# A change to a kernel

A Trainium2 kernel in Tile. Each change is traced through the code before it is run; then its result is given, and at the end why.

## The inputs

From the reference program:

~~~python
kernel_name = 'mk_seq_preln_d4_jaxref_r8_3be235'
~~~

The reference program's inputs, by name, type and shape:

~~~text
L0_attn_x: float32 [2, 1024, 128]
L0_attn_ln_g: float32 [128]
L0_attn_ln_b: float32 [128]
L0_attn_W_in: float32 [128, 512]
L0_attn_conv_w: float32 [256, 4]
L0_attn_conv_b: float32 [256]
L0_attn_W_xp: float32 [256, 40]
L0_attn_W_dt: float32 [8, 256]
L0_attn_b_dt: float32 [256]
L0_attn_A_log: float32 [256, 16]
L0_attn_D_param: float32 [256]
L0_attn_W_out: float32 [256, 128]
L0_attn_res_scale: float32 [1]
L0_ffn_wg: float32 [32, 128]
L0_ffn_w1: float32 [32, 128, 128]
L0_ffn_w2: float32 [32, 128, 128]
L0_ffn_w3: float32 [32, 128, 128]
L0_ffn_sw1: float32 [128, 128]
L0_ffn_sw2: float32 [128, 128]
L0_ffn_sw3: float32 [128, 128]
L1_attn_wq: float32 [128, 128]
L1_attn_w_down: float32 [128, 64]
L1_attn_wk_up: float32 [64, 128]
L1_attn_wv_up: float32 [64, 128]
L1_attn_wo: float32 [128, 128]
L1_ffn_router_w: float32 [128, 8]
L1_ffn_router_b: float32 [8]
L1_ffn_w1: float32 [8, 128, 512]
L1_ffn_b1: float32 [8, 512]
L1_ffn_w2: float32 [8, 512, 128]
L1_ffn_b2: float32 [8, 128]
L1_ffn_ow1: float32 [128, 512]
L1_ffn_ob1: float32 [512]
L1_ffn_ow2: float32 [512, 128]
L1_ffn_ob2: float32 [128]
L2_attn_Wq: float32 [128, 128]
L2_attn_Wk: float32 [128, 128]
L2_attn_Wv: float32 [128, 128]
L2_attn_Wo: float32 [128, 128]
L2_ffn_weight: float32 [128, 128]
L2_ffn_alpha: float32 [1]
L2_ffn_bias: float32 [128]
L3_attn_qkv_w: float32 [128, 384]
L3_attn_qkv_b: float32 [384]
L3_attn_qn_scale: float32 [8]
L3_attn_qn_bias: float32 [8]
L3_attn_kn_scale: float32 [8]
L3_attn_kn_bias: float32 [8]
L3_attn_ttt_gate: float32 [128, 512]
L3_attn_ttt_val: float32 [128, 512]
L3_attn_ttt_proj: float32 [512, 128]
L3_attn_proj_w: float32 [128, 128]
L3_attn_proj_b: float32 [128]
L3_ffn_router_w: float32 [7, 128]
L3_ffn_w_gate: float32 [7, 128, 512]
L3_ffn_w_up: float32 [7, 128, 512]
L3_ffn_w_down: float32 [7, 512, 128]
L3_ffn_sw_gate: float32 [1, 128, 512]
L3_ffn_sw_up: float32 [1, 128, 512]
L3_ffn_sw_down: float32 [1, 512, 128]
~~~

## The kernel

This version passes the check below. Parts that the changes do not touch are left out, as marked.

~~~python
from contextlib import ExitStack
import numpy as np
import concourse.bass as bass
import concourse.tile as tile
from concourse import mybir
from concourse.ap import dram_disjoint_views
F32 = mybir.dt.float32
BF16 = mybir.dt.bfloat16
I32 = mybir.dt.int32
AF = mybir.ActivationFunctionType
ALU = mybir.AluOpType
AX = mybir.AxisListType
# ... lines 13 to 15 left out
N = 2048
NT = N // P
D = 128
# ... lines 19 to 42 left out
def _constants():
    r = np.arange(P)
    parts = {}
    parts["ident"] = np.eye(P)
    parts["upper"] = (r[:, None] < r[None, :]).astype(np.float32)
    c = np.arange(192)
    for name, q, k in (("bandq", r[:, None], c[None, :] - 64), ("bandk", c[None, :], r[:, None])):
        parts[name] = np.where((k <= q) & (k >= q - 63), 0.0, NEG)
    page = np.arange(4)
    for name in ("rowq", "rowk"):
        parts[name] = np.zeros((P, P))
    parts["rowk"][0:3] = 1.0
    parts["rowq"][3:7] = (r[:, None] // 32 == page).T
    parts["rowk"][3:7] = np.where(r[:, None] // 32 > page, NEG, 0.0).T
    inv = 1.0 / 10000.0 ** (np.arange(0, 8, 2, dtype=np.float32) / 8)
    ang = np.outer(np.arange(L, dtype=np.float32), inv).astype(np.float32)
    parts["cos"] = np.tile(np.repeat(np.cos(ang).T, 2, 0), (16, 1))
    parts["sin"] = np.tile(np.repeat(np.sin(ang).T, 2, 0) * np.tile([-1.0, 1.0], 4)[:, None], (16, 1))
    parts["slot0"] = np.broadcast_to(np.arange(32) * 320 + 1, (P, 32))
    parts["slot1"] = np.broadcast_to(np.arange(8) * 160 + 1, (P, 8))
    parts["own"] = r[:, None] + 1 + P * np.arange(80)
    parts["tok"] = r[:, None] + P * np.arange(NT)
    parts["thr"] = np.broadcast_to(P * np.arange(NT), (P, NT))
    parts["plane"] = np.broadcast_to(N * np.arange(4) - 16 * N, (P, 4))
    parts["tile"] = np.broadcast_to(np.arange(38), (P, 38))
    return np.ascontiguousarray(
        np.concatenate([parts[n].astype(np.float32) for n, _ in _CONST_COLS], 1)
# ... lines 70 to 88 left out
class Route:
    E, CAP, K, HB = 32, 320, 4, NT // 2
    W = D + 2 * K + 1
    def __init__(self, net, pool, keep, h):
        self.net, self.nc, self.pool, self.h = net, net.nc, pool, h
        self.xf = keep.tile([P, self.HB, self.W], F32, tag="xf", name="xf")
        self.xfT = keep.tile([P, self.HB * P], F32, tag="xfT", name="xfT")
        self.idx = keep.tile([P, self.HB, self.K], I32, tag="idx", name="idx")
# ... lines 97 to 106 left out
        self.nc.gpsimd.tensor_copy(self.xf[:, :, self.W - 1 : self.W], net.tok[:, s].unsqueeze(2))
# ... lines 108 to 126 left out
    def apply(self, x):
# ... lines 128 to 132 left out
        for i in range(self.HB):
            src, out = self.half(x)[:, i, :], self.xf[:, i, 0:D]
# ... lines 135 to 138 left out
    def turn(self, t, g):
        for j in range(4):
            self.net.tr(t[:, j * P : (j + 1) * P], self.xf[:, 4 * g + j, 0:D])
        self.net.evac(self.xfT[:, g * CH : (g + 1) * CH], t)
    def logits(self, t):
        nc, E, HB = self.nc, self.E, self.HB
        lg = t[:, 0 : HB * E].rearrange("p (n e) -> p n e", n=HB)
        for i in range(HB):
            self.net.mm(lg[:, i, :], self.xfT[:, i * P : (i + 1) * P], self.wgT)
        sco, mx = self.sco, self.mx = self.tile("sco", E), self.tile("mx")
        nc.vector.tensor_reduce(mx, lg, AX.X, ALU.max)
        nc.vector.tensor_tensor(sco, lg, mx.unsqueeze(2).to_broadcast([P, HB, E]), ALU.subtract)
    def scores(self):
        self.nc.scalar.activation(self.sco, self.sco, AF.Exp)
    def choose(self):
        nc, net, E, HB = self.nc, self.net, self.E, self.HB
        sco, mx, full = self.sco, self.mx, [P, HB, E]
        nc.vector.tensor_reduce(mx, sco, AX.X, ALU.add)
        nc.vector.reciprocal(mx, mx)
        nc.vector.tensor_tensor(sco, sco, mx.unsqueeze(2).to_broadcast(full), ALU.mult)
        gm, ke, mk = self.tile("gm", 8), self.tile("ke", E), self.tile("mk", E)
        nc.vector.tensor_reduce(gm, sco.rearrange("p n (g e) -> p n g e", g=8), AX.X, ALU.max)
        kg, _ = net.topk_mask(gm, 4, 8, self.seg8, self.pool, "g")
        nc.vector.tensor_copy(
            ke.rearrange("p n (g e) -> p n g e", g=8), kg.unsqueeze(3).to_broadcast([P, HB, 8, 4])
        )
        nc.vector.tensor_tensor(mk, sco, ke, ALU.mult)
        nc.vector.scalar_tensor_tensor(mk, ke, -1.0, mk, ALU.add, ALU.add)
        self.sel, _ = net.topk_mask(mk, self.K, E, self.seg32, self.pool, "e")
    def count(self, t):
        n = self.HB * self.E
        sf = self.sel.rearrange("p n e -> p (n e)")
        self.net.mm(t[:, 0:n], self.net.upper, sf)
        self.net.mm(t[:, n:], self.net.ones, sf)
        c = self.pool.tile([P, 2, self.HB, self.E], F32, tag="cnt", name="cnt")
        self.nc.scalar.copy(c.rearrange("p k n e -> p (k n e)"), t)
        self.inc, self.tot = c[:, 0], c[:, 1]
    def place(self):
        nc, net, E, HB, K, CAP, xf, sco, sel = (
            self.nc, self.net, self.E, self.HB, self.K, self.CAP, self.xf, self.sco, self.sel,
        )
        full, four = [P, HB, E], [P, HB, K, E]
        pos, kp, v8 = self.tile("pos", E), self.tile("mk", E), self.tile("v8", 8)
        if self.h:
            nc.vector.tensor_copy(pos[:, 0, :], self.carry)
        else:
            nc.vector.memset(pos[:, 0, :], 0.0)
        for i in range(1, HB):
            nc.vector.tensor_tensor(pos[:, i, :], pos[:, i - 1, :], self.tot[:, i - 1, :], ALU.add)
        if self.h == 0:
            nc.vector.tensor_tensor(self.carry, pos[:, HB - 1, :], self.tot[:, HB - 1, :], ALU.add)
        nc.vector.tensor_tensor(pos, pos, self.inc, ALU.add)
        nc.vector.scalar_tensor_tensor(kp, pos, float(CAP), sel, ALU.is_lt, ALU.mult)
        nc.vector.tensor_tensor(pos, pos, net.slot0.unsqueeze(1).to_broadcast(full), ALU.add)
        nc.vector.tensor_tensor(pos, pos, kp, ALU.mult)
        for i in range(HB):
            nc.vector.max(v8[:, i, :], pos[:, i, :])
        v = xf[:, :, D : D + K]
        nc.vector.tensor_copy(v, v8[:, :, 0:K])
        f = self.tile("slf", K)
        nc.vector.tensor_scalar(f, v, 0.0, float(E * CAP + 1), ALU.is_equal, ALU.mult)
        nc.vector.scalar_tensor_tensor(f, v, -1.0, f, ALU.add, ALU.add)
        nc.vector.tensor_copy(self.idx, f)
        wt, ws, hit = self.tile("ke", E), self.tile("ws"), self.tile("hit", K, E)
        nc.vector.tensor_tensor(wt, sco, sel, ALU.mult)
        nc.vector.tensor_reduce(ws, wt, AX.X, ALU.add)
        nc.vector.tensor_scalar_add(ws, ws, 1e-9)
        nc.vector.reciprocal(ws, ws)
        nc.vector.tensor_tensor(wt, wt, ws.unsqueeze(2).to_broadcast(full), ALU.mult)
        nc.vector.tensor_tensor(hit, pos.unsqueeze(2).to_broadcast(four), v.unsqueeze(3).to_broadcast(four), ALU.is_equal)
# ... lines 209 to 214 stand in the diff
                    out=ins[(self.h * self.HB + i) * self.K + k],
                    out_offset=bass.IndirectOffsetOnAxis(ap=self.idx[:, i, k : k + 1], axis=0),
                    in_=self.xf[:, i, :],
                    in_offset=None,
                    bounds_check=self.E * self.CAP - 1,
                    oob_is_err=False,
                )
class Net:
    def __init__(self, ctx, tc, a, out):
        self.ctx, self.tc, self.nc, self.a, self.out = ctx, tc, tc.nc, a, out
        self.turn = 0
    def pool(self, ctx, name, bufs=1, **kw):
        return ctx.enter_context(self.tc.tile_pool(name=name, bufs=bufs, **kw))
    def psum(self, ctx, name, bufs=1):
        return self.pool(ctx, name, bufs, space=PSUM)
    def evac(self, out, in_):
        self.turn ^= 1
        if self.turn:
            self.nc.vector.tensor_copy(out, in_)
        else:
            self.nc.scalar.copy(out, in_)
    def mm(self, out, lhsT, rhs, start=True, stop=True):
        self.nc.tensor.matmul(out, lhsT, rhs, start=start, stop=stop)
    def tr(self, out, in_):
        n = in_.shape[0]
        self.nc.tensor.transpose(out, in_, self.ident[:n, :n])
    def row(self, pool, src, width, tag):
        t = pool.tile([P, width], F32, tag=tag, name=tag)
        self.nc.sync.dma_start(t, src.partition_broadcast(P))
        return t
    def ln_tiles(self, pool, tag):
        return (
            pool.tile([P, NT, 6], F32, tag=tag + "st", name=tag + "st"),
            pool.tile([P, NT, 2], F32, tag=tag + "mv", name=tag + "mv"),
            pool.tile([P, 2, NT], F32, tag=tag + "rs", name=tag + "rs"),
        )
    def ln_group(self, x, out, tiles, g):
        self.ln_stats(x, tiles, g)
        self.ln_apply(x, out, tiles, g)
    def ln_stats(self, x, tiles, g):
        nc = self.nc
        st, mv, rstd = tiles
        s = slice(4 * g, 4 * g + 4)
        for i in range(4 * g, 4 * g + 4):
            nc.vector.bn_stats(st[:, i, :], x[:, i, :])
            nc.vector.bn_aggr(mv[:, i, :], st[:, i, :])
        r = rstd[:, 0, s]
        nc.vector.tensor_scalar_add(r, mv[:, s, 1], EPS)
        nc.scalar.activation(r, r, AF.Sqrt)
    def ln_apply(self, x, out, tiles, g):
        nc = self.nc
        st, mv, rstd = tiles
        s = slice(4 * g, 4 * g + 4)
        r, m = rstd[:, 0, s], rstd[:, 1, s]
        nc.vector.reciprocal(r, r)
        nc.vector.scalar_tensor_tensor(m, mv[:, s, 0], -1.0, r, ALU.mult, ALU.mult)
        for i in range(4 * g, 4 * g + 4):
            if i % 2:
                nc.vector.tensor_scalar(
                    out[:, i, :], x[:, i, :], mv[:, i, 0:1], rstd[:, 0, i : i + 1],
                    ALU.subtract, ALU.mult,
                )
            else:
                nc.scalar.activation(
# ... lines 279 to 302 left out
        NT = vals.shape[1]
# ... lines 304 to 354 left out
        for g in range(4):
            nc.sync.dma_start(self.x[:, 4 * g : 4 * g + 4, :], xv[:, 4 * g : 4 * g + 4, :])
        tab = self.tab = c.tile([P, TAB], F32, tag="tab", name="tab")
        at = 0
        for n, w in _CONST_COLS[:-2]:
            setattr(self, n, tab[:, at : at + w])
            at += w
        self.eye = c.tile([P, P], BF16, tag="eye", name="eye")
        self.ones = c.tile([P, P], F32, tag="ones", name="ones")
        nc.gpsimd.memset(self.ones, 1.0)
        self.zeros = c.tile([P, 2, D], F32, tag="zeros", name="zeros")
        nc.gpsimd.memset(self.zeros, 0.0)
        self.nought = c.tile([48, 256], BF16, tag="nought", name="nought")
        nc.gpsimd.memset(self.nought, 0.0)
        self.wbig = self.pool(self.ctx, "wbig")
        self.dram = self.pool(self.ctx, "dram", space=DRAM)
        self.none = self.dram.tile([3, 4 * L], BF16, name="none", tag="none")
    def tables(self):
        self.nc.sync.dma_start(self.tab, self.a["consts"][:, 0:TAB])
        self.nc.vector.tensor_copy(self.eye, self.ident)
    def rows(self):
        self.xe0 = self.dram.tile([32 * 320, 137], F32, name="xe0", tag="xe0")
        self.oe0 = self.dram.tile([4 * N + 1, D], F32, name="oe0", tag="oe0")
        self.xe1 = self.dram.tile([8 * 160, D], F32, name="xe1", tag="xe1")
        self.oe1 = self.dram.tile([8 * 160 + 1, D], F32, name="oe1", tag="oe1")
        self.xe3 = self.dram.tile([38 * P, 133], F32, name="xe3", tag="xe3")
        self.oe3 = self.dram.tile([2 * N + 1, D], F32, name="oe3", tag="oe3")
    def zero_rows(self, zero, t, parts):
        nc = self.nc
        n, w = t.shape
        m = n // P // max(parts, 1)
        v = t[0 : n // P * P, :].rearrange("(p m) d -> p m d", p=P)
        for k in range(parts):
            nc.sync.dma_start(v[:, k * m : (k + 1) * m, :], zero[:, 0:w].unsqueeze(1).to_broadcast([P, m, w]))
        if n % P:
            nc.sync.dma_start(t[n - 1 : n, :], zero[0:1, 0:w])
    def big(self):
        return self.wbig.tile([P, 12288], F32, tag="wbig", name="wbig")
    def load_mamba(self, ctx):
        nc, a = self.nc, self.a
        keep = self.pool(ctx, "m_keep", side="right")
        first = ExitStack()
        early = self.pool(first, "m_early", side="right")
        ln = early.tile([P, 2], F32, tag="ln", name="ln")
        for n, name in enumerate(("ln_g", "ln_b")):
            nc.sync.dma_start(ln[:, n : n + 1], a["L0_attn_" + name].unsqueeze(1))
        self.tables()
        w_in = early.tile([P, 512], F32, tag="w_in", name="w_in")
        nc.sync.dma_start(w_in, a["L0_attn_W_in"])
        conv = early.tile([P, 4], F32, tag="conv", name="conv")
        nc.sync.dma_start(conv, a["L0_attn_conv_w"][P : 2 * P])
        vecs = keep.tile([P, 3, 2], F32, tag="vecs", name="vecs")
        nc.sync.dma_start(vecs[:, 0, :], a["L0_attn_conv_b"].rearrange("(h p) -> p h", p=P))
        taps = early.tile([P, P, 4], F32, tag="taps", name="taps")
        nc.sync.dma_start(taps, a["L0_attn_conv_w"][0:P].partition_broadcast(P))
        w_xp = early.tile([P, 2, 40], F32, tag="w_xp", name="w_xp")
        nc.sync.dma_start(w_xp, a["L0_attn_W_xp"].rearrange("(h p) r -> p h r", p=P))
        w_dt = early.tile([8, 256], F32, tag="w_dt", name="w_dt")
        nc.sync.dma_start(w_dt, a["L0_attn_W_dt"])
        for n, name in ((1, "b_dt"), (2, "D_param")):
            nc.sync.dma_start(vecs[:, n, :], a["L0_attn_" + name].rearrange("(h p) -> p h", p=P))
        am = keep.tile([P, 2, 16], F32, tag="am", name="am")
        nc.sync.dma_start(am, a["L0_attn_A_log"].rearrange("(h p) n -> p h n", p=P))
        w_out = keep.tile([P, 2, D], F32, tag="w_out", name="w_out")
        nc.sync.dma_start(w_out, a["L0_attn_W_out"].rearrange("(h p) d -> p h d", p=P))
# ... lines 420 to 426 stand in the diff
        G = L // CH
        w_u = early.tile([P, 4, P], F32, tag="w_u", name="w_u")
        nc.gpsimd.tensor_tensor(
            w_u, taps.rearrange("p e k -> p k e"), w_in[:, 0:P].unsqueeze(1).to_broadcast([P, 4, P]), ALU.mult
        )
        w_cb = early.tile([P, 2, 48], F32, tag="w_cb", name="w_cb")
        nc.gpsimd.memset(w_cb, 0.0)
        nc.gpsimd.tensor_copy(w_cb[:, :, 0:NS], w_xp[:, :, 24:40])
        nc.gpsimd.tensor_copy(w_cb[:, :, 32:48], w_xp[:, :, 8:24])
        nc.gpsimd.tensor_copy(zero[:, 0:1], w_u[:, 0, 0:1])
        nc.gpsimd.memset(zero, 0.0)
        self.zero_rows(zero, self.xe0, 4)
        u2 = keep.tile([P, 2, N], F32, tag="u2", name="u2")
        zs = keep.tile([P, 2, N], F32, tag="zs", name="zs")
        dt = keep.tile([P, 2, N], F32, tag="dt", name="dt")
        dtuT = keep.tile([P, NT, 256], F32, tag="dtuT", name="dtuT")
        bT = keep.tile([P, NT, NS], F32, tag="bT", name="bT")
        lw = keep.tile([P, 2, L], F32, tag="lw", name="lw")
        cd = self.dram.tile([NS, N], F32, name="cd", tag="cd")
        with first as ctx2:
            pa = self.pool(ctx2, "m_a", side="right")
            ps = self.psum(ctx2, "m_ps", bufs=4)
            ps2 = self.psum(ctx2, "m_ps2", bufs=2)
            h2 = pa.tile([P, NT, D], F32, tag="h2", name="h2")
            xnT = pa.tile([P, B, L + 3], F32, tag="xnT", name="xnT")
            up = pa.tile([P, B, L + 3], F32, tag="up", name="up")
            w8 = pa.tile([8, 256], F32, tag="w8", name="w8")
            w_f = pa.tile([P, 2, 256], F32, tag="w_f", name="w_f")
            nc.gpsimd.memset(xnT[:, :, 0:3], 0.0)
            nc.gpsimd.memset(up[:, :, 0:3], 0.0)
            both = [(b, hf) for b in range(B) for hf in range(2)]
            def cols(b, g):
                return slice(b * L + g * CH, b * L + (g + 1) * CH)
            st = pa.tile([P, NT, 6], F32, tag="st", name="st")
            mv = pa.tile([P, NT, 2], F32, tag="mv", name="mv")
            sca = pa.tile([P, 4, NT], F32, tag="sca", name="sca")
            cv = pa.tile([P, B, L], F32, tag="cv", name="cv")
            def moments(g):
                s = slice(4 * g, 4 * g + 4)
                for i in range(4 * g, 4 * g + 4):
                    nc.vector.bn_stats(st[:, i, :], x[:, i, :])
                    nc.vector.bn_aggr(mv[:, i, :], st[:, i, :])
                m, v = mv[:, s, 0], mv[:, s, 1]
                r, r2, mr, mr2 = (sca[:, k, s] for k in range(4))
                nc.vector.tensor_scalar_add(r, v, EPS)
                nc.scalar.activation(r, r, AF.Sqrt)
                nc.vector.reciprocal(r, r)
                nc.vector.tensor_tensor(r2, v, r, ALU.mult)
                nc.vector.tensor_tensor(r2, r2, r, ALU.mult)
                nc.vector.tensor_scalar_add(r2, r2, EPS)
                nc.scalar.activation(r2, r2, AF.Sqrt)
                nc.vector.reciprocal(r2, r2)
                nc.vector.scalar_tensor_tensor(mr, m, -1.0, r, ALU.mult, ALU.mult)
                nc.vector.tensor_tensor(mr2, mr, r2, ALU.mult)
                nc.vector.tensor_tensor(r2, r, r2, ALU.mult)
                nc.vector.tensor_scalar_add(r, r, 1.0)
            def apply(g):
                for i in range(4 * g, 4 * g + 4):
                    if i % 2:
                        nc.vector.tensor_scalar(
                            h2[:, i, :], x[:, i, :], sca[:, 1, i : i + 1], sca[:, 3, i : i + 1], ALU.mult, ALU.add
                        )
                    else:
                        nc.scalar.activation(
                            h2[:, i, :], x[:, i, :], AF.Identity,
# ... lines 492 to 602 left out
        with ExitStack() as ctx2:
# ... lines 604 to 644 left out
                if n == 0:
                    ys[hf] = ps_y.tile([P, L], F32, tag=f"y{hf}", name=f"y{hf}")
                hc = carried.pop(u)
                for g in range(G):
                    s = slice(g * CH, (g + 1) * CH)
                    self.mm(ys[hf][:, s], self.ident, hc[:, s], start=n == 0, stop=n == NS - 1)
            def close(b, hf):
                tok = slice(b * L, (b + 1) * L)
                yt = sc.tile([P, L], F32, tag="h", name="yt")
                nc.vector.scalar_tensor_tensor(
                    yt, u2[:, hf, tok], vecs[:, 2, hf : hf + 1], ys[hf], ALU.mult, ALU.add
                )
                nc.vector.tensor_tensor(zs[:, hf, tok], zs[:, hf, tok], yt, ALU.mult)
            def project(b, g):
                o = ps_b.tile([P, 4, D], F32, tag="b", name="o")
                for i in range(4):
                    for hf in range(2):
                        at = b * L + (4 * g + i) * P
                        self.mm(
                            o[:, i, :], zs[:, hf, at : at + P], w_out[:, hf, :],
                            start=hf == 0, stop=hf == 1,
                        )
                s = slice(b * TPB + 4 * g, b * TPB + 4 * g + 4)
                nc.vector.scalar_tensor_tensor(x[:, s, :], o, res, x[:, s, :], ALU.mult, ALU.add)
            def turn(hf):
                t = ps_b.tile([P, TPB, P], F32, tag="b", name="dtuT")
                for i in range(TPB):
                    self.tr(t[:, i, :], lw[:, hf, i * P : (i + 1) * P])
                self.evac(dtuT[:, TPB:NT, hf * P : (hf + 1) * P], t)
            def ring():
                return ps_b.tile([P, L], F32, tag="b", name="ring")
            def gate():
                t = ring()
                self.tr(t[:, 0:32], route.wg)
                nc.scalar.copy(route.wgT, t[:, 0:32])
            after = {4: [lambda: turn(0)], 8: [lambda: turn(1)], 34: [lambda: project(0, 0)], 35: [lambda: project(0, 1)]}
            if route:
                after.update({
                    32: [gate],
                    36: [lambda: route.stats(x, 0)],
                    37: [lambda: route.stats(x, 1)],
                    39: [route.roots],
                    40: [lambda: route.apply(x)],
                    42: [lambda: route.turn(ring()[:, 0:CH], 0)],
                    43: [lambda: route.turn(ring()[:, 0:CH], 1)],
                    45: [lambda: route.logits(ring()[:, 0:CH])],
                    46: [route.scores],
                    47: [route.choose],
                    53: [lambda: route.count(ring()[:, 0:CH])],
                    54: [route.place],
                })
            last = {u: (b, hf) for u, (b, n, hf) in enumerate(units) if n == NS - 1}
            eng = mybir.EngineType
            with tc.manual_schedule(engines={eng.PE, eng.Activation, eng.Pool}):
                for k in range(2):
                    scale(k, 0)
                    scale(k, 1)
                    make(k)
                for u in range(len(units)):
                    carry(u)
                    if u - 2 in last:
                        close(*last[u - 2])
                    if u + 2 < len(units):
                        make(u + 2)
                    if u:
# ... lines 710 to 715 stand in the diff
                    project(1, g)
    def moe0_first(self):
        room = self.big()
        safe = 2 * 4096 + 1024
        r = Route(self, Room(room[:, 0:5120]), Room(room[:, safe:]), 0)
        r.room, r.wg = room, r.pool.tile([32, D], F32, tag="wg", name="wg")
        return r
    def moe0(self, first, ins, begin_next=None):
        nc, tc, a, x = self.nc, self.tc, self.a, self.x
        E, CAP, K = 32, 320, 4
        W = D + 2 * K + 1
        room = first.room
        wts = room.rearrange("p (k e h) -> p k e h", k=3, e=E)
        w1, w3, w2 = wts[:, 0], wts[:, 1], wts[:, 2]
        with ExitStack() as ctx:
            po = self.pool(ctx, "e_one")
            wk = self.pool(ctx, "e_k", bufs=2)
            ps = self.psum(ctx, "e_ps", bufs=2)
            sw = po.tile([P, 3, P], F32, tag="sw", name="sw")
            for k, name in enumerate(("sw1", "sw3", "sw2")):
                nc.sync.dma_start(sw[:, k, :], a["L0_ffn_" + name])
            second = Route(self, po, po, 1)
            second.wgT, second.carry = first.wgT, first.carry
            zero = po.tile([P, W], F32, tag="zero", name="zero")
            nc.gpsimd.memset(zero, 0.0)
            def load(parts):
                for s, k in parts:
                    name = ("w1", "w3", "w2")[k]
                    nc.sync.dma_start(
                        wts[:, k, s : s + 8, :], a["L0_ffn_" + name][s : s + 8].rearrange("e d h -> d e h")
                    )
            outs = dram_disjoint_views(self.oe0, E * CAP // P)
            def shared(g):
                xfT = (first, second)[g // 2].xfT
                s = slice(g % 2 * CH, (g % 2 + 1) * CH)
                p1 = ps.tile([P, CH], F32, tag="p1", name="p1")
                p3 = ps.tile([P, CH], F32, tag="p3", name="p3")
                self.mm(p1, sw[:, 0, :], xfT[:, s])
                self.mm(p3, sw[:, 1, :], xfT[:, s])
                hs = wk.tile([P, CH], F32, tag="hs", name="hs")
                nc.scalar.activation(hs, p1, AF.Silu)
                nc.vector.tensor_tensor(hs, hs, p3, ALU.mult)
                o = ps.tile([P, 4, D], F32, tag="o", name="o")
                for j in range(4):
                    self.mm(o[:, j, :], hs[:, j * P : (j + 1) * P], sw[:, 2, :])
                s = slice(4 * g, 4 * g + 4)
                nc.vector.tensor_tensor(x[:, s, :], x[:, s, :], o, ALU.add)
            pairs = {}
            def take(q):
                xe = wk.tile([P, 5, W], F32, tag="xe", name="xe", bufs=4)
                nc.sync.dma_start(xe, self.xe0[q * 640 : (q + 1) * 640, :].rearrange("(n p) d -> p n d", p=P))
                xeT = wk.tile([P, 640], F32, tag="xeT", name="xeT")
                ta = ps.tile([P, CH], F32, tag="o", name="ta")
                tb = ps.tile([P, CH], F32, tag="o2", name="tb")[:, 0:P]
                for j in range(4):
                    self.tr(ta[:, j * P : (j + 1) * P], xe[:, j, 0:D])
                self.tr(tb, xe[:, 4, 0:D])
                nc.scalar.copy(xeT[:, 0:512], ta)
                nc.vector.tensor_copy(xeT[:, 512:640], tb)
                hit = wk.tile([P, 5, K], F32, tag="hit", name="hit")
                tmp = wk.tile([P, 5, K], F32, tag="tmp", name="tmp")
                w = self.last_w = wk.tile([P, 5], F32, tag="w", name="w", bufs=5)
                row = wk.tile([P, 5], F32, tag="row", name="row")
                dst = wk.tile([P, 5], I32, tag="dst", name="dst", bufs=5)
                own = self.own[:, 5 * q : 5 * q + 5]
                nc.vector.tensor_tensor(
                    hit, xe[:, :, D : D + K], own.unsqueeze(2).to_broadcast([P, 5, K]), ALU.is_equal
                )
                nc.vector.tensor_tensor(tmp, hit, xe[:, :, D + K : D + 2 * K], ALU.mult)
                nc.vector.tensor_reduce(w, tmp, AX.X, ALU.add)
                nc.vector.tensor_tensor(tmp, hit, self.plane.unsqueeze(1).to_broadcast([P, 5, K]), ALU.mult)
                nc.vector.tensor_reduce(row, tmp, AX.X, ALU.add)
                nc.vector.scalar_tensor_tensor(row, row, float(16 * N), xe[:, :, W - 1], ALU.add, ALU.add)
                nc.vector.tensor_scalar(dst, row, float(4 * N), None, ALU.min)
                pairs[q] = [xeT, w, dst]
            def into(q):
                xeT = pairs[q][0]
                hT = wk.tile([P, 640], F32, tag="hT", name="hT")
                for m in range(2):
                    e = 2 * q + m
                    s = slice(m * CAP, (m + 1) * CAP)
                    p1 = ps.tile([P, CH], F32, tag="p1", name="p1")
                    p3 = ps.tile([P, CH], F32, tag="p3", name="p3")
                    self.mm(p1[:, :CAP], w1[:, e, :], xeT[:, s])
                    self.mm(p3[:, :CAP], w3[:, e, :], xeT[:, s])
                    nc.scalar.activation(hT[:, s], p1[:, :CAP], AF.Silu)
                    nc.vector.tensor_tensor(hT[:, s], hT[:, s], p3[:, :CAP], ALU.mult)
                pairs[q][0] = hT
            def out_of(q):
                hT, w, dst = pairs.pop(q)
                oa = ps.tile([P, 4, D], F32, tag="o", name="oa")
                ob = ps.tile([P, CH], F32, tag="o2", name="ob")[:, 0:D]
                ea, eb = w2[:, 2 * q, :], w2[:, 2 * q + 1, :]
                self.mm(oa[:, 0, :], hT[:, 0:128], ea)
                self.mm(oa[:, 1, :], hT[:, 128:256], ea)
                self.mm(oa[0:64, 2, :], hT[:, 256:320], ea)
                self.mm(oa[64:128, 2, :], hT[:, 320:384], eb)
                self.mm(oa[:, 3, :], hT[:, 384:512], eb)
                self.mm(ob, hT[:, 512:640], eb)
                oe = wk.tile([P, 5, D], F32, tag="oe", name="oe", bufs=4)
                nc.vector.tensor_tensor(
                    oe[:, 0:4, :], oa, w[:, 0:4].unsqueeze(2).to_broadcast([P, 4, D]), ALU.mult
                )
                nc.scalar.activation(oe[:, 4, :], ob, AF.Copy, scale=w[:, 4:5])
                for j in range(5):
                    nc.gpsimd.indirect_dma_start(
                        out=outs[5 * q + j],
                        out_offset=bass.IndirectOffsetOnAxis(ap=dst[:, j : j + 1], axis=0),
                        in_=oe[:, j, :],
                        in_offset=None,
                        bounds_check=4 * N - 1,
                        oob_is_err=False,
                    )
# ... lines 829 to 842 stand in the diff
                r.apply(x)
                for g in range(2):
                    r.turn(ps.tile([P, CH], F32, tag="o", name="tp"), g)
                r.logits(ps.tile([P, CH], F32, tag="o2", name="lg"))
                r.scores()
                r.choose()
                r.count(ps.tile([P, CH], F32, tag="o2", name="pos"))
                r.place()
                r.send(ins)
                for g in range(NCHUNK):
                    shared(g)
                load(late)
            begun = None
            with tc.manual_schedule(engines={eng.PE}):
                n = E // 2
                take(0)
                for q in range(n):
                    into(q)
                    if q + 1 < n:
                        take(q + 1)
                    out_of(q)
                    if q == 6 and begin_next:
                        begun = begin_next(self.last_w[0:1, 0:1])
            ov = self.oe0[0 : 4 * N, :].rearrange("(k n p) d -> p k n d", k=K, p=P)
            for g in range(NCHUNK):
                s = slice(4 * g, 4 * g + 4)
                for k in range(K):
                    r = wk.tile([P, 4, D], F32, tag="r", name="r", bufs=4)
                    nc.sync.dma_start(r, ov[:, k, s, :])
                    nc.vector.tensor_tensor(x[:, s, :], x[:, s, :], r, ALU.add)
        return begun
    def attn1_begin(self, ctx, after=None):
        nc, a = self.nc, self.a
        po = self.pool(ctx, "a_one", side="right")
        wo = po.tile([P, D], F32, tag="wo", name="wo")
        nc.sync.dma_start(wo, a["L1_attn_wo"])
        sets = []
        fixed = po.tile([7, 2, P], BF16, tag="fixed", name="fixed")
        if after is not None:
            nc.gpsimd.tensor_copy(fixed[0:1, :, 0:1], after.unsqueeze(1).to_broadcast([1, 2, 1]))
        nc.vector.tensor_copy(fixed[:, 0, :], self.rowq[0:7, :])
        nc.vector.tensor_copy(fixed[:, 1, :], self.rowk[0:7, :])
        for n in range(3):
            s = []
            for k, m in enumerate("qk"):
                t = po.tile([P, 4, L], BF16, tag=f"{m}s{n}", name=f"{m}s")
                nc.sync.dma_start(
                    t[72:79].rearrange("p j (i t) -> p (j i) t", t=P),
                    fixed[:, k : k + 1, :].to_broadcast([7, 4 * TPB, P]),
                )
                s.append(t)
            sets.append(s)
        stacks = self.stacks("a")
        nc.sync.dma_start(self.none.rearrange("r (p n) -> (r p) n", p=16), self.nought)
        wq = po.tile([P, 2, D], F32, tag="wq", name="wq")
        nc.sync.dma_start(wq[:, 0, :], a["L1_attn_wq"])
        wd = po.tile([P, 64], F32, tag="wd", name="wd")
        nc.sync.dma_start(wd, a["L1_attn_w_down"])
        wk = po.tile([64, 2, D], F32, tag="wk", name="wk")
        nc.sync.dma_start(wk[:, 0, :], a["L1_attn_wk_up"])
        wv = po.tile([64, D], F32, tag="wv", name="wv")
        nc.sync.dma_start(wv, a["L1_attn_wv_up"])
        cs = po.tile([P, 2, L], F32, tag="cs", name="cs")
        nc.scalar.dma_start(cs.rearrange("p k l -> p (k l)"), a["consts"][:, TAB : TAB + 2 * L])
        for w in (wq, wk):
# ... lines 908 to 1068 left out
    def split3(self, v, keys, g, stacks, pool):
        nc = self.nc
        hi, mid, lo = parts = [pool.tile([P, CH], BF16, tag=f"part{c}", name="part", bufs=4) for c in range(3)]
# ... lines 1072 to 1079 left out
        for c in range(5 if keys else 3):
            eng.dma_start(t[c, :, :, s], parts[c % 3])
# ... lines 1082 to 1130 left out
    def project1(self, o, wo, n, pw, ps):
        nc, x = self.nc, self.x
        st = {}
        def first():
# ... lines 1135 to 1144 left out
        def second():
# ... lines 1146 to 1153 left out
        return first, second, third
# ... lines 1155 to 1159 left out
        def piece(e, after=None):
# ... lines 1161 to 1169 left out
    def moe1(self, wts):
        nc, a, x = self.nc, self.a, self.x
        E, CAP = 8, 160
        w1, w2 = wts
        with ExitStack() as ctx:
# ... lines 1175 to 1189 left out
            xf = po.tile([P, NT, D], F32, tag="xf", name="xf")
            xfT = po.tile([P, N], F32, tag="xfT", name="xfT")
            vm = po.tile([P, NT], F32, tag="vm", name="vm")
            self.layernorm(x, xf, po, "l")
            with ExitStack() as ctx2:
# ... lines 1195 to 1197 left out
                self.transpose_tokens(xf, xfT, ps2)
# ... lines 1199 to 1217 left out
                views = dram_disjoint_views(self.xe1, NT)
                for i in range(NT):
                    nc.gpsimd.indirect_dma_start(
                        out=views[i],
                        out_offset=bass.IndirectOffsetOnAxis(ap=idx[:, i : i + 1], axis=0),
                        in_=xf[:, i, :],
# ... lines 1224 to 1251 left out
            nc.sync.dma_start(xe, self.xe1.rearrange("(n p) d -> p n d", p=P))
# ... lines 1253 to 1258 left out
            for e in range(E):
# ... lines 1260 to 1274 left out
                nc.sync.dma_start(self.oe1[e * CAP : e * CAP + 128, :], oe[:, 0, :])
                nc.sync.dma_start(self.oe1[e * CAP + 128 : (e + 1) * CAP, :], oe[:32, 1, :])
            for i in range(NT):
                gt = wk.tile([P, D], F32, tag="gt", name="gt", bufs=4)
                nc.gpsimd.indirect_dma_start(
                    out=gt,
                    out_offset=None,
                    in_=self.oe1,
# ... lines 1283 to 1494 left out
    def newton_schulz(self, accs, grad_scale, pool, ps_a, ps, ps_s):
        nc = self.nc
        ca, cb, cc = 3.4445, -4.775, 2.0315
        W = 512
# ... lines 1499 to 1606 left out
    def ttt(self):
        nc, a, x = self.nc, self.a, self.x
        H, HD, W = 16, 8, 512
# ... lines 1610 to 1779 left out
    def moe3(self, wts):
        nc, a, x, tc = self.nc, self.a, self.x, self.tc
        E, TL = 7, 38
        with ExitStack() as ctx:
# ... lines 1784 to 1794 left out
            xf = po.tile([P, NT, 133], F32, tag="xf", name="xf")
# ... lines 1796 to 1799 left out
            self.layernorm(x, xf[:, :, 0:D], po, "l")
            flat = wts.rearrange("p e k h -> p (e k h)")
            def turn(g):
                t = ps.tile([P, CH], F32, tag="tp", name="tp")
                for j in range(4):
                    self.tr(t[:, j * P : (j + 1) * P], xf[:, 4 * g + j, 0:D])
# ... lines 1806 to 1809 left out
            def route(sel, m8, inc, tot):
# ... lines 1811 to 1842 left out
                nc.gpsimd.tensor_copy(xf[:, :, D : D + 2], v)
# ... lines 1844 to 1853 left out
                for k in range(2):
                    nc.vector.tensor_tensor(hit, pos, v[:, :, k : k + 1].to_broadcast([P, NT, 8]), ALU.is_equal)
                    nc.vector.tensor_tensor(hit, hit, cw, ALU.mult)
                    nc.vector.tensor_reduce(xf[:, :, D + 2 + k], hit, AX.X, ALU.add)
                views = dram_disjoint_views(self.xe3, NT * 2)
                for i in range(NT):
                    for k in range(2):
                        nc.gpsimd.indirect_dma_start(
                            out=views[i * 2 + k],
                            out_offset=bass.IndirectOffsetOnAxis(ap=idx[:, i, k : k + 1], axis=0),
                            in_=xf[:, i, :],
# ... lines 1865 to 1900 left out
            outs = dram_disjoint_views(self.oe3, TL)
            none = float(4 * N)
            groups, tiles = {}, {}
            def take(q):
                m = min(4, TL - q)
                xe = wk.tile([P, 4, 133], F32, tag="xe", name="xe", bufs=3)
                nc.sync.dma_start(
                    xe[:, :m, :], self.xe3[q * P : (q + m) * P, :].rearrange("(n p) d -> p n d", p=P)
# ... lines 1909 to 1956 left out
                at, hT = tiles.pop(t)
                _, w, dst = groups[t // 4]
                o = ps.tile([P, 4, D], F32, tag="o", name="oe")[:, 0, :]
                for c in range(4):
                    self.mm(
                        o, hT[:, c * P : (c + 1) * P], flat[:, bass.ds(at + (2 * CH + c * P), P)],
                        start=c == 0, stop=c == 3,
                    )
                os_ = wk.tile([P, D], F32, tag="os", name="os", bufs=4)
                nc.scalar.activation(os_, o, AF.Copy, scale=w[:, t % 4 : t % 4 + 1])
                nc.gpsimd.indirect_dma_start(
                    out=outs[t],
                    out_offset=bass.IndirectOffsetOnAxis(ap=dst[:, t % 4 : t % 4 + 1], axis=0),
                    in_=os_,
                    in_offset=None,
                    bounds_check=2 * N - 1,
                    oob_is_err=False,
                )
            with tc.manual_schedule(engines={mybir.EngineType.PE}):
                t = ps.tile([P, CH], F32, tag="tp", name="rwp")
                self.tr(t[:, :E], rw)
                nc.vector.tensor_copy(rwT, t[:, :E])
                t = ps.tile([P, 4, NT, 8], F32, tag="o", name="rt")
                lg, inc, tot = t[:, 0], t[:, 1], t[:, 2]
                for g in range(NCHUNK + 1):
                    if g < NCHUNK:
                        turn(g)
                    if g:
                        for i in range(4 * g - 4, 4 * g):
                            self.mm(lg[:, i, 0:E], xfT[:, i * P : (i + 1) * P], rwT)
                sel, m8 = select(lg)
                for c in range(4):
                    hidden(0, c)
                sf = sel.rearrange("p n e -> p (n e)")
                self.mm(tot.rearrange("p n e -> p (n e)"), self.ones, sf)
                self.mm(inc.rearrange("p n e -> p (n e)"), self.upper, sf)
                nc.gpsimd.tensor_copy(xf[:, :, D + 4 : D + 5], self.tok.unsqueeze(2))
                route(sel, m8, inc, tot)
                for g in range(1, NCHUNK):
                    for c in range(4):
                        hidden(g, c)
                        if c == 1:
                            down(g - 1)
                down(NCHUNK - 1)
                take(0)
                for t in range(TL + 2):
                    if t < TL:
                        into(t)
                        if t % 4 == 2 and t + 2 < TL:
                            take(t + 2)
                    if 0 < t <= TL:
                        over(t - 1)
                    if t > 1:
                        out_of(t - 2)
            ov = self.oe3[0 : 2 * N, :].rearrange("(k n p) d -> p k n d", k=2, p=P)
            for g in range(NCHUNK):
                s = slice(4 * g, 4 * g + 4)
                r = wk.tile([P, 2, 4, D], F32, tag="r", name="r", bufs=4)
                nc.sync.dma_start(r[:, 0], ov[:, 0, s, :])
                nc.scalar.dma_start(r[:, 1], ov[:, 1, s, :])
                for k in range(2):
                    nc.vector.tensor_tensor(x[:, s, :], x[:, s, :], r[:, k], ALU.add)
    def run(self, stages):
        self.setup()
# ... lines 2021 to 2039 stand in the diff
                for r in (self.xe1, self.oe1, self.xe3, self.oe3):
                    self.zero_rows(self.zeros.rearrange("p k d -> p (k d)"), r, 1)
            if 2 in stages:
                self.attn1(ctx, begun, load1)
        if load1 and 2 not in stages:
            self.loaded, piece = load1()
            for e in range(8):
                piece(e)
        if 3 in stages:
            self.moe1(self.loaded)
        w3 = self.load_moe3() if 7 in stages else None
        if 4 in stages:
            self.attn2()
        if 5 in stages:
            self.ternary()
        if 6 in stages:
            self.ttt()
        if 7 in stages:
            self.moe3(w3)
        ov = self.out.rearrange("b l d -> (b l) d").rearrange("(n p) d -> p n d", p=P)
        for g in range(4):
            self.nc.sync.dma_start(ov[:, 4 * g : 4 * g + 4, :], self.x[:, 4 * g : 4 * g + 4, :])
def program(tc, a, out, stages=tuple(range(8))):
    with ExitStack() as ctx:
        Net(ctx, tc, a, out).run(stages)
def kernel(**inputs):
    import concourse.bacc as _bacc
    from concourse.bass_utils import run_bass_kernel_spmd as _run
    nc = _bacc.Bacc("TRN2", target_bir_lowering=False, num_devices=1)
    arrays, a = {}, {}
    def give(name, v):
        v = np.ascontiguousarray(v)
        arrays[f"in_{name}_dram"] = v
        return nc.dram_tensor(
            f"in_{name}_dram", v.shape, mybir.dt.from_np(v.dtype), kind="ExternalInput"
        ).ap()
    for name, v in inputs.items():
        a["x" if name == "L0_attn_x" else name] = give(name, v)
    a["consts"] = give("consts", _constants())
    out = nc.dram_tensor("out_0_dram", (B, L, D), F32, kind="ExternalOutput").ap()
    with tile.TileContext(nc) as tc:
        program(tc, a, out)
    r = _run(nc, [arrays], core_ids=[0])
    return r.results[0]["out_0_dram"]
~~~

## The check

Each version is built for the chip and then run in the instruction-level simulator with its race detector on. The run must end, and the outputs must be finite and agree with the reference within bounds. A version can fail by a data race, a semaphore race, a deadlock, NaN or inf, wrong values, a read of memory that it has not written, or a refusal by the build. The simulator fills memory that was never written with NaN and refuses most reads of bytes that still belong to an earlier tile. Tile gives a tile its slot at its first write; tiles of one tag take their slots in the order in which the code first writes them, while other ready work may be reordered; a deadlock over slots is found when the kernel is built.

## Change 1, to the kernel above

~~~diff
--- before.py
+++ after.py
@@ -209,6 +209,10 @@
         nc.vector.tensor_tensor(hit, hit, wt.unsqueeze(2).to_broadcast(four), ALU.mult)
         nc.vector.tensor_reduce(xf[:, :, D + K : D + 2 * K], hit, AX.X, ALU.add)
     def send(self, ins):
+        if self.h == 0:
+            self.nc.gpsimd.tensor_copy(
+                self.room[0:1, 5120:9216].rearrange("p (k c) -> p k c", c=1024)[:, :, 0], self.xf[0:1, 0:4, D + self.K]
+            )
         for i in range(self.HB):
             for k in range(self.K):
                 self.nc.gpsimd.indirect_dma_start(
@@ -420,7 +424,7 @@
         res = self.row(keep, a["L0_attn_res_scale"], 1, "res")
         zero = early.tile([P, 137], F32, tag="zero", name="zero")
         return keep, first, early, w_in, ln, taps, conv, vecs, w_xp, w_dt, am, res, w_out, zero
-    def mamba(self, weights, route=None):
+    def mamba(self, weights, route=None, ins=None):
         nc, tc, x = self.nc, self.tc, self.x
         keep, first, early, w_in, ln, taps, conv, vecs, w_xp, w_dt, am, res, w_out, zero = weights
         NS = 16
@@ -710,6 +714,8 @@
                         add(u - 1)
                     for f in after.get(u, ()):
                         f()
+                if route:
+                    route.send(ins)
                 add(len(units) - 1)
                 close(1, 1)
                 for g in range(G):
@@ -829,14 +835,10 @@
             eng = mybir.EngineType
             late = [(8, 2), (16, 2), (24, 2)]
             with tc.manual_schedule(engines={eng.PE, eng.Activation, eng.DVE, eng.Pool}):
-                nc.gpsimd.tensor_copy(
-                    room[0:1, 5120:9216].rearrange("p (k c) -> p k c", c=1024)[:, :, 0], first.xf[0:1, 0:4, D + K]
-                )
+                r = second
                 load([(s, k) for s in range(0, 32, 8) for k in range(3) if (s, k) not in late])
                 for t, parts in ((self.oe0, 4), (self.xe1, 1), (self.xe3, 2), (self.oe1, 0), (self.oe3, 0)):
                     self.zero_rows(zero, t, parts)
-                first.send(ins)
-                r = second
                 r.stats(x, 0)
                 r.stats(x, 1)
                 r.roots()
@@ -2021,19 +2023,19 @@
         self.rows()
         with ExitStack() as ctx:
             if 0 in stages:
-                first = None
+                first = ins = None
                 weights = self.load_mamba(ctx)
                 if 1 in stages:
                     first = self.moe0_first()
                     self.nc.sync.dma_start(first.wg, self.a["L0_ffn_wg"])
-                self.mamba(weights, first)
+                    ins = dram_disjoint_views(self.xe0, NT * 4)
+                self.mamba(weights, first, ins)
             else:
                 self.tables()
         load1 = self.load_moe1 if 3 in stages else None
         with ExitStack() as ctx:
             begin = (lambda after: self.attn1_begin(ctx, after)) if 2 in stages else None
             if 1 in stages:
-                ins = dram_disjoint_views(self.xe0, NT * 4)
                 begun = self.moe0(first, ins, begin)
             else:
                 begun = begin(None) if begin else None
~~~

### Trace

1. The diff, hunk by hunk.
 - `Route.send` gains, for `h == 0`, a Pool copy of four floats from `self.xf[0:1, 0:4, D + self.K]` into `self.room` columns 5120 to 9216, step 1024.
 - `mamba` gains a parameter `ins=None`.
 - After the unit loop of `mamba`, `route.send(ins)` stands before `add(len(units) - 1)`.
 - `moe0` loses the same copy and `first.send(ins)`; `r = second` moves up.
 - `run` builds `ins` over `self.xe0` before `mamba` instead of before `moe0`.

2. Operands of the copy. The output view of 4096 columns becomes k=4, c=1024, and `[:, :, 0]` gives [1, 4] at columns 5120, 6144, 7168, 8192. The input is partition 0, slots 0 to 3, column 128+4 = 132, also [1, 4]. Both are F32 in SBUF and start at partition 0, so Pool may run it; the Trainium skill bars Pool only from PSUM. `self.room` is set in `moe0_first` on `first`, the only Route built there with `h` 0. `second` has no `room`, but its `h` is 1, so the branch is skipped. `D` is the module's 128 and `self.K` the class's 4. Legal, and every name exists.

3. Who writes column 132 before the copy? `place` does, with `tensor_reduce(xf[:, :, D + K : D + 2 * K], hit, AX.X, ALU.add)`. It is called from `after[54]`, inside the loop, and `send` comes after the loop. Units are 2 batches × 16 states × 2 halves = 64, agreeing with `n == NS - 1` and the (b, n, hf) triples; 54 is inside 0..63. The reduce is on VectorE and the copy on Pool, so Tile must place a wait; both address the same tracked `wbig` tile. The read follows the write in the traced order, so a RAW dependency exists.

4. Do the four written words hit live data? `Room(room[:, 0:5120])` holds the temporaries and `Room(room[:, safe:])`, with safe = 8192+1024 = 9216, holds `xf`, `xfT`, `idx`. The words at 5120, 6144, 7168 and 8192 lie between the two. Which loads cover them? Chunk (s, k) begins at 4096k + 128s: (8,1)=5120, (16,1)=6144, (24,1)=7168, (0,2)=8192. These loads remain after the copy in program order, now in `moe0`, so each is a WAW successor of it. The weights overwrite the words; nothing of the copied values survives into a matmul.

5. The rows that are scattered. `send` reads `self.idx[:, i, k]` and all 137 columns of `xf[:, i, :]`. Columns 0:128 come from `apply` at unit 40, 128:132 from `tensor_copy(v, v8...)`, 132:136 from the reduce, and 136 from the Pool copy of `net.tok`. `idx` comes from `tensor_copy(self.idx, f)`. For i=0, k=0 the view is `ins[0]`, for i=4, k=2 `ins[18]`, for i=7, k=3 `ins[31]`. `second.send` starts at 8·4 = 32 and ends at 63. The list has NT·4 = 64 views. No index is reused or out of range.

6. Does the zero fill of `xe0` still precede the scatter? `self.zero_rows(zero, self.xe0, 4)` runs at the start of `mamba`: m = 10240/128/4 = 20, four DMAs on the sync queue. The scatter is issued from Pool, and the Trainium skill (DMA page) says nothing orders two DMAs except the completion semaphore. So a Tile dependency is needed. The scatters are still separated from the fill by 64 units of work, but distance is no ordering. The question is whether views built before the fill still see it, since `ins` is now made before any write of `xe0`.

7. That question, tested. If a view copied the parent's history only at creation, the fill would be missed. `moe0` shows the same order on another tensor: `outs = dram_disjoint_views(self.oe0, E * CAP // P)` is made before `zero_rows(zero, t, parts)` fills `self.oe0`, whose first write is that fill, and the scatters through `outs[5 * q + j]` follow. They overwrite filled rows, so an unseen fill would be a race there. `rows()` allocates both DRAM tiles identically. So the views resolve accesses against the parent when an access is made, not at creation. The helper's body is not printed, so this rests on that use.

8. The readers of `xe0`. `take(0)` loads `self.xe0[0:640, :]` through the parent after both sends, and `take(15)` the rows up to 10240. Both sends are earlier in the trace, one in `mamba`, one in `moe0`; the parent read depends on all 64 views. Moving 32 of them earlier takes no edge away.

9. Can the in-order Pool queue lock? In `mamba` PE, Activation and Pool keep traced order. Pool's copy waits for `place` on VectorE; `place` waits for `count`, on PE and Activation at unit 53, all traced before. What follows on Pool, if `add(63)` has any Pool work (lines left out), waits behind 32 descriptor builds. `close(1, 1)` and `project(1, g)` come later in the trace on every engine and feed nothing that `place` needs. All edges point forward, so no cycle forms.

10. Slots and later overwrites. `send` allocates no tile. `xe0`, `wbig` and `tab` outlive `mamba`. The mamba `zero` tile is read only by the fill. The temporaries of `first` in columns 0:5120 are overwritten by loads (0..24, 0) and (0, 1) after `place`'s accesses; the late loads at 9216, 10240 and 11264 cover `first.xf` and `idx`, and remain after `shared`, so they wait for the scatter reads as WAR.

11. The removed block in `moe0`. `r = second` is used only from `r.stats(x, 0)` on, and the name is bound before. The zero loop touches `oe0`, `xe1`, `xe3`, `oe1`, `oe3`, none of them `xe0`. Nothing there relied on `first.send` as a wait except through the tiles. `second.place` reads `carry`, written by `first.place`, unchanged.

12. Weighing. The riskiest new access is the scatter into `xe0` through views built before the fill; the `outs` order on `oe0` closes it as far as the printed lines go. The remaining places show tracked, forward dependencies and values equal to before. The forecast is that the version passes, with the unprinted view helper as the residual doubt.

Verdict before the run: it passes the check (chance of passing: 86 in 100).

### Result

The version passed the check.

## Why change 1 passed

A near version read memory that it had not written, or went out of bounds:

~~~text
RuntimeError: Attempt to read data for sbuf tensor wbig_115 (id: 23) accessed memory that's partially uninitialized
~~~

From that version to this one:

~~~diff
--- before.py
+++ after.py
@@ -837,4 +837,7 @@
             with tc.manual_schedule(engines={eng.PE, eng.Activation, eng.DVE, eng.Pool}):
                 r = second
+                load([(s, k) for s in range(0, 32, 8) for k in range(3) if (s, k) not in late])
+                for t, parts in ((self.oe0, 4), (self.xe1, 1), (self.xe3, 2), (self.oe1, 0), (self.oe3, 0)):
+                    self.zero_rows(zero, t, parts)
                 r.stats(x, 0)
                 r.stats(x, 1)
~~~

The code decides the near fault: expert matmuls read `wts`, a view of the `wbig` room, so every column read needs a writer. `load([(s, k) for s in range(0, 32, 8) for k in range(3) if (s, k) not in late])` issues 9 of the 12 chunks and `load(late)` the other 3; together they cover all 12 × 1024 = 12288 columns.

The near version lacked that first `load` and the `zero_rows` loop. Only the 3 late chunks were then loaded, and elsewhere the room held just what `first`'s temporaries and the four-word copy had left. The message reports a read of `wbig_115` that is "partially uninitialized". Likely the reader is an expert matmul in `into` or `out_of`; the message does not name it. The absent zero fills were not what this message reports; their own effect was not run.

The place where the moved `send` could most easily have broken is order. `route.send(ins)` stands after `after[54]` has called `place`, and after the fill `self.zero_rows(zero, self.xe0, 4)`. The four copied words, at 5120, 6144, 7168 and 8192, are overwritten by the loads of (8, 1), (16, 1), (24, 1) and (0, 2), still later in program order. The pass agrees with that in the simulator and settles nothing about a chip.

The trace in hindsight. The forecast was right. Steps 3 to 8 decided it: `place` precedes `send`, and the fill of `xe0` precedes the scatter. Recounted: chunk starts 5120, 6144, 7168, 8192; view indices 0, 18, 31 and 32 to 63 out of 64; m = 20; 32 scatters for `first`.

Step 7 rested on the unprinted body of `dram_disjoint_views` and inferred it from `outs`; the run with the race detector on reported no race there. Step 9 left open any Pool work in `add(63)`; no deadlock occurred. Steps 4 and 10 named loads that overwrite old data, but none counted that early plus late loads fill all 12 chunks, which is what the near version failed on.

To carry over. When a block holding a moved call is rewritten, check that the loads beside it survive and, with the late ones, cover every chunk of the shared room that later matmuls read.
